# A change to a kernel

A Trainium2 kernel in raw Bass. Each change is traced through the code before it is run; then its result is given, and at the end why.

## The inputs

From the reference program:

~~~python
kernel_name = 'mk_prb_d1_jaxref_r4_7ad9c8'
~~~

The reference program's inputs, by name, type and shape:

~~~text
L0_attn_x: float32 [4, 1024, 256]
L0_attn_qkv_w: float32 [256, 768]
L0_attn_qkv_b: float32 [768]
L0_attn_rq_w: float32 [256, 64]
L0_attn_rq_b: float32 [64]
L0_attn_rkv_w: float32 [256, 128]
L0_attn_rkv_b: float32 [128]
L0_attn_rout_w: float32 [64, 256]
L0_attn_rout_b: float32 [256]
L0_attn_out_w: float32 [256, 256]
L0_attn_out_b: float32 [256]
L0_attn_gl_w: float32 [16, 1]
L0_attn_gr_w: float32 [16, 1]
L0_ffn_gate_w: float32 [64, 256]
L0_ffn_gate_bias: float32 [64]
L0_ffn_We_gate: float32 [64, 256, 128]
L0_ffn_We_up: float32 [64, 256, 128]
L0_ffn_We_down: float32 [64, 128, 256]
L0_ffn_Ws_gate: float32 [256, 128]
L0_ffn_Ws_up: float32 [256, 128]
L0_ffn_Ws_down: float32 [128, 256]
~~~

## The kernel

This version passes the check below. Parts that the changes do not touch are left out, as marked.

~~~python
from contextlib import ExitStack
import concourse.bass as bass
import concourse.mybir as mybir
from concourse.alu_op_type import AluOpType as ALU
ACT = mybir.ActivationFunctionType
AX_X = mybir.AxisListType.X
F32 = mybir.dt.float32
I32 = mybir.dt.int32
U32 = mybir.dt.uint32
BF16 = mybir.dt.bfloat16
P = 128
B, S, D = 4, 1024, 256
T = B * S
NB = T // P
BPS = S // P
DC = D // P
H, HD = 16, 16
HPC = P // HD
NPAIR = H // 2
LD, LH = 64, 4
LHD = LD // LH
VA = HD + 2
NLAT = 64
CH = S // NLAT
LPB = P // CH
PPC = NPAIR // DC
E, F, K = 64, 128, 8
G, TG = 8, 4
EPG = E // G
SCALE = 2.5
TILES = (T * K + E * (P - 1)) // P // 4 * 4 + 4
SLOTS = TILES * P
PAIRS = TILES // 2
PE_ROUND = 8
XS, YS = 4, 2
NX = 4
XN = 8
PER = NB // NX
HALF = NB // 2
MIX = 5
QT = -(-TILES // P)
RING = 8
WE = 3 * D
ROWS = 4
ROUND = 2.0 ** 23
MANY = 9
ZROWS = 4
FIRST_ROUND = 2
FILL = 3e38
EPS = 1e-5
NEG = -1e30
FLOOR = -1e20
TINY = 1e-30
def build(nc, A, out):
    with ExitStack() as ctx:
        def sb(name, shape, dt=F32):
            return ctx.enter_context(nc.sbuf_tensor(name, shape, dt))
        def ps(name, shape):
            return ctx.enter_context(nc.psum_tensor(name, shape, F32))
        def sem(name):
            return ctx.enter_context(nc.semaphore(name))
        x_all = sb("x_all", [P, NB, D])
        xT_all = sb("xT_all", [P, NB, DC, P])
        wqk = sb("wqk", [P, DC, 2 * D])
        wv = sb("wv", [P, DC, H, HD + 1])
        wrq = sb("wrq", [P, DC, 2 * LD])
        wrkv = sb("wrkv", [P, DC, 2 * LD])
        wout = sb("wout", [P, DC, D])
        wrout = sb("wrout", [P, D + H])
        wsg = sb("wsg", [P, DC, F])
        wsu = sb("wsu", [P, DC, F])
        wsd = sb("wsd", [F, D])
# ... lines 73 to 96 left out
        ra_t, rb_t, scores_t, sc_t = (table(n) for n in (0, 1, 3, 4))
        assert RING * WE <= 3 * NB * E
        ring_gu = shared_mem[:, 0:RING * 2 * D].rearrange("p (r c n) -> p r c n", r=RING, c=DC)
        ring_d = shared_mem[:, RING * 2 * D:RING * WE].rearrange("p (r n) -> p r n", r=RING)
        rows_in = shared_mem[:, 0:ROWS * K * D].rearrange("p (j k d) -> p j k d", j=ROWS, k=K)
        gbias = sb("gbias", [P, E])
        lower = sb("lower", [P, G, G])
        before = sb("before", [P, P], BF16)
# ... lines 105 to 120 left out
        ends_row = sb("ends_row", [1, E], I32)
        x_out_st = sb("x_out_st", [P, 2, D])
        idx_st = sb("idx_st", [P, ROWS, K], U32)
        xTs = sb("xTs", [P, DC, P])
        qz = sb("qz", [P, DC, HPC, P])
# ... lines 126 to 148 left out
        met = sb("met", [1, 4])
# ... lines 150 to 241 left out
        remote_ready = sem("remote_ready")
        remote_kept = sem("remote_kept")
        mix_steps = sem("mix_steps")
        z_ready = sem("z_ready")
        tz_ready = sem("tz_ready")
        local_kept = sem("local_kept")
        mixed_ready = sem("mixed_ready")
        mixed_turned = sem("mixed_turned")
        mixedT_ready = sem("mixedT_ready")
        out_ready = sem("out_ready")
        acc_done = sem("acc_done")
        stored = sem("stored")
        blocks_begun = sem("blocks_begun")
        cleared = sem("cleared")
        zeros_ready = sem("zeros_ready")
        route_steps = sem("route_steps")
        sel_ready = sem("sel_ready")
        ranks_ready = sem("ranks_ready")
        slots_ready = sem("slots_ready")
        tiles_ready = sem("tiles_ready")
        experts_known = sem("experts_known")
        words_ready = sem("words_ready")
        ranks_kept = sem("ranks_kept")
        scatter_in = [sem(f"scatter_in{j}") for j in range(2)]
        scattered = [sem(f"scattered{j}") for j in range(2)]
        weights_in = [sem(f"weights_in{j}") for j in range(2)]
        experts_ready = sem("experts_ready")
        pairs_done = sem("pairs_done")
        xs_in = [sem(f"xs_in{j}") for j in range(XS)]
        xs_turned = sem("xs_turned")
        xsT_ready = sem("xsT_ready")
        wt_ready = sem("wt_ready")
        gu_ready = sem("gu_ready")
        silu_ready = sem("silu_ready")
        h_ready = sem("h_ready")
        y_kept = sem("y_kept")
        y_out = [sem(f"y_out{j}") for j in range(YS)]
        idx_ready = sem("idx_ready")
        rows_ready = [sem(f"rows_ready{j}") for j in range(ROWS)]
        rows_landed = sem("rows_landed")
        weights_kept = sem("weights_kept")
        combine_steps = sem("combine_steps")
        combined = sem("combined")
        slot_rows = nc.dram_tensor("slot_rows", (SLOTS, D), F32, kind="Internal").ap()
        slot_outs = nc.dram_tensor("slot_outs", (SLOTS, D), F32, kind="Internal").ap()
        xn_tiles = nc.dram_tensor("xn_tiles", (NB, P, D), F32, kind="Internal").ap()
        slot_pairs = slot_rows.rearrange("(u a p) d -> u p a d", a=2, p=P)
        out_pairs = slot_outs.rearrange("(u a p) d -> u p a d", a=2, p=P)
        xt = A["L0_attn_x"].rearrange("b (t p) d -> p (b t) d", p=P)
        yt = out.rearrange("b (t p) d -> p (b t) d", p=P)
        rows = lambda w: w.rearrange("(c p) n -> p c n", p=P)
        col = lambda b, n: b.rearrange("(c p) -> p c", p=n)
        W_ALL = 16 * 20
        block = ctx.enter_context(nc.Block())
        @block.sync
        def _(sp):
            def load_x(n):
                t = slice(n * PER, (n + 1) * PER)
                sp.dma_start(x_all[:, t, :], xt[:, t, :]).then_inc(x_in[n], 16)
            load_x(0)
            sp.dma_start(gate_rows, A["L0_ffn_gate_w"]).then_inc(gate_in, 16)
            for n in range(1, NX):
                load_x(n)
            spread = lambda v: v.partition_broadcast(P)
            with nc.allow_non_contiguous_dma("biases, one value a partition"):
                sp.dma_start(gbias[:], spread(A["L0_ffn_gate_bias"])).then_inc(gate_in, 16)
                for dst, src in (
# ... lines 309 to 320 left out
                    (brq[0:LD, :], col(A["L0_attn_rq_b"], LD)),
                    (brq[LD:2 * LD, :], col(A["L0_attn_rq_b"], LD)),
                    (brk[:], col(A["L0_attn_rkv_b"], P)),
                    (brv[:], spread(A["L0_attn_rkv_b"][LD:2 * LD])),
                    (bout[:], spread(A["L0_attn_out_b"])),
                    (gl[:], spread(A["L0_attn_gl_w"].rearrange("d a -> (d a)"))),
                    (gr[:], spread(A["L0_attn_gr_w"].rearrange("d a -> (d a)"))),
                ):
                    sp.dma_start(dst, src).then_inc(w_in, 16)
                sp.wait_ge(wrout_cleared, 1)
                sp.dma_start(wrout[LD:LD + 1, 0:D], A["L0_attn_rout_b"].rearrange("(a d) -> a d", a=1)).then_inc(w_in, 16)
            for i in range(NB):
                sp.wait_ge(xn_staged, i + 1)
                sp.dma_start(xn_tiles[i], xn_st[:, i % XN, :]).then_inc(xn_out[i % XN], 16)
            clear = slot_rows.rearrange("(n p r) d -> n p (r d)", p=P, r=ZROWS)
            sp.wait_ge(zeros_ready, 1)
            with sp.Fori(0, SLOTS // (P * ZROWS)) as n:
                sp.dma_start(clear[n], zeros).then_inc(cleared, 16)
            sp.wait_ge(tiles_ready, 1)
            with nc.allow_non_contiguous_dma("a column to a row"):
                for q in range(QT):
                    sp.dma_start(expert_row[0:1, q * P:(q + 1) * P], tile_ei[:, q:q + 1]).then_inc(experts_known, 16)
            def stage_scatter(j, i, first):
                if not first:
                    sp.wait_ge(scattered[j], 16 * K * i)
                sp.dma_start(x_out_st[:, j, :], xn_tiles[2 * i + j]).then_inc(scatter_in[j], 16)
            sp.wait_ge(slots_ready, 1)
            for j in range(XN):
                sp.wait_ge(xn_out[j], 16 * (NB // XN))
            for j in range(2):
                stage_scatter(j, 0, True)
            with sp.Fori(1, NB // 2) as g:
                for j in range(2):
                    stage_scatter(j, g, False)
            for j in range(2):
                sp.wait_ge(scattered[j], 16 * K * NB // 2)
            sp.wait_ge(probs_turned, HALF * NPAIR)
            sp.wait_ge(masked, 2 * HALF * NPAIR)
            sp.wait_ge(probs, 2 * HALF * NPAIR)
            def load_pair(j, g, first):
                u = g * XS + j
                if not first:
                    sp.wait_ge(xs_turned, u - XS + 1)
                sp.dma_start(xs[:, j, :, :], slot_pairs[u]).then_inc(xs_in[j], 16)
            def store_pair(j, u):
                sp.wait_ge(y_kept, u + 1)
                sp.dma_start(out_pairs[u], ys[:, j % YS, :, :]).then_inc(y_out[j % YS], 16)
            for j in range(XS):
                load_pair(j, 0, True)
            with sp.Fori(1, PAIRS // XS) as g:
                for j in range(XS):
                    load_pair(j, g, False)
                    store_pair(j, (g - 1) * XS + j)
            for j in range(XS):
                store_pair(j, PAIRS - XS + j)
            for j in range(YS):
                sp.wait_ge(y_out[j], 16 * (PAIRS // YS))
            with sp.Fori(0, NB) as i:
                sp.wait_ge(combined, i + 1)
                sp.wait_ge(acc_done, i + 1)
                sp.dma_start(yt[:, i, :], x_all[:, i, :]).then_inc(stored, 16)
            sp.wait_ge(stored, 16 * NB)
        @block.gpsimd
        def _(pool):
            steps = 0
            def after(ins):
                nonlocal steps
                steps += 1
                ins.then_inc(pool_order, 1)
                pool.wait_ge(pool_order, steps)
            def fill(v, value, tests):
                for pattern, base, mult, op in tests:
                    after(nc.gpsimd.affine_select(out=v, in_=v, compare_op=op, fill=value, base=base,
                                                  pattern=pattern, channel_multiplier=mult))
# ... lines 395 to 398 left out
            after(nc.gpsimd.memset(eps[:], EPS))
            pool.sem_inc(ident_ready, 1)
            nc.gpsimd.memset(zeros, 0.0).then_inc(zeros_ready, 1)
            after(nc.gpsimd.memset(ones[:], 1.0))
# ... lines 403 to 430 left out
            pool.wait_ge(w_in, W_ALL)
            nc.gpsimd.tensor_scalar(brk[:], brk[:], float(CH), None, ALU.mult).then_inc(brk_ready, 1)
            def gate_column(dst, src, g, n):
                by_head = lambda x: x.rearrange("p (h d) -> p h d", d=HD)
                prod = by_head(gate_mul[:, 0:n * HD])
                after(nc.gpsimd.tensor_tensor(prod, by_head(src), g[:].unsqueeze(1).broadcast_to([P, n, HD]), ALU.mult))
                half = HD // 2
                while half > 1:
                    after(nc.gpsimd.tensor_tensor(prod[:, :, 0:half], prod[:, :, 0:half], prod[:, :, half:2 * half], ALU.add))
                    half //= 2
                after(nc.gpsimd.tensor_tensor(dst, prod[:, :, 0], prod[:, :, 1], ALU.add))
# ... lines 442 to 446 left out
            gate_column(wrout[:, D:D + H], wrout[:, 0:D], gr, H)
            pool.sem_inc(gate_cols, 1)
            with pool.Fori(0, NB // 2) as g:
                for j in range(2):
                    i = g * 2 + j
                    pool.wait_ge(xn_staged, i + 1)
                    pool.wait_ge(consts, 1)
                    nc.gpsimd.tensor_tensor(x_all[:, i, :], x_all[:, i, :], bout[:], ALU.add).then_inc(x_biased, 1)
            def stage_indices(j, t, n):
                pool.sem_inc(blocks_begun, 1)
                nc.gpsimd.tensor_copy(idx_st[:, j, :], slot_idx[:, t, :]).then_inc(idx_ready, 1)
            def load_expert(j, e, first):
                if not first:
                    end = pool.value_load(ends_row[0:1, bass.ds(e - RING, 1)], min_val=1, max_val=PAIRS + 1)
                    pool.wait_ge(pairs_done, end)
                r = e % RING
                pool.dma_start(ring_gu[:, r, :, 0:F], rows(A["L0_ffn_We_gate"][e])).then_inc(weights_in[j], 16)
                pool.dma_start(ring_gu[:, r, :, F:2 * F], rows(A["L0_ffn_We_up"][e])).then_inc(weights_in[j], 16)
                pool.dma_start(ring_d[:, r, :], A["L0_ffn_We_down"][e]).then_inc(weights_in[j], 16)
            def announce(j, g):
                pool.wait_ge(weights_in[j], 48 * (g + 1))
                pool.sem_inc(experts_ready, 1)
            def scatter(j, g, first=False, last=False):
                i = ROWS * g + j
                if not last:
                    if not first:
                        pool.wait_ge(scattered[(j + 1) % 2], 16 * K * ((ROWS // 2) * g + (j - 3) // 2 + 1))
                    stage_indices((j + 1) % ROWS, i + 1, i + 1)
                pool.wait_ge(scatter_in[j % 2], 16 * ((ROWS // 2) * g + j // 2 + 1))
                pool.wait_ge(idx_ready, i + 1)
                pool.sem_inc(blocks_begun, 1)
                for k in range(K):
                    pool.indirect_dma_start(slot_rows, bass.IndirectOffsetOnAxis(ap=idx_st[:, j, k:k + 1], axis=0),
                                            x_out_st[:, j % 2, :], None).then_inc(scattered[j % 2], 16)
            pool.wait_ge(slots_ready, 1)
            load_expert(0, 0, True)
            load_expert(1, 1, True)
            with pool.Fori(1, RING // 2) as g:
                for j in range(2):
                    announce(j, g - 1)
                    load_expert(j, 2 * g + j, True)
            pool.wait_ge(cleared, 16 * (SLOTS // (P * ZROWS)))
            pool.wait_ge(acc_done, FIRST_ROUND)
            stage_indices(0, 0, 0)
            for j in range(ROWS):
                scatter(j, 0, first=j < 3)
            with pool.Fori(1, NB // ROWS - 1) as g:
                for j in range(ROWS):
                    scatter(j, g)
            for j in range(ROWS):
                scatter(j, NB // ROWS - 1, last=j == ROWS - 1)
            with pool.Fori(RING // 2, E // 2) as g:
                for j in range(2):
                    announce(j, g - 1)
                    load_expert(j, 2 * g + j, False)
            for j in range(2):
                announce(j, E // 2 - 1)
            def announce_rows(j, g):
                pool.wait_ge(rows_ready[j], 16 * K * (g + 1))
                pool.sem_inc(rows_landed, 1)
            def gather(j, g, first=False, last=False):
                i = ROWS * g + j
                if not last:
                    if not first:
                        pool.wait_ge(rows_ready[(j + 1) % ROWS], 16 * K * (g + (j + 1) // ROWS))
                    stage_indices((j + 1) % ROWS, i + 1, NB + i + 1)
                if isinstance(g, int) and g == 0:
                    pool.wait_ge(idx_ready, NB + i + 1)
                    pool.sem_inc(blocks_begun, 1)
                else:
                    pool.wait_ge(combined, i - ROWS + 1)
                    pool.sem_inc(blocks_begun, 1)
                    pool.wait_ge(idx_ready, NB + i + 1)
                    pool.sem_inc(blocks_begun, 1)
                for k in range(K):
                    pool.indirect_dma_start(rows_in[:, j, k, :], None, slot_outs,
                                            bass.IndirectOffsetOnAxis(ap=idx_st[:, j, k:k + 1], axis=0)
                                            ).then_inc(rows_ready[j], 16)
                if not (isinstance(g, int) and i == 0):
                    announce_rows((j - 1) % ROWS, g + (j - 1) // ROWS)
            for j in range(2):
                pool.wait_ge(scattered[j], 16 * K * (NB // 2))
            for j in range(YS):
                pool.wait_ge(y_out[j], 16 * (PAIRS // YS))
            pool.wait_ge(weights_kept, 1)
            stage_indices(0, 0, NB)
            for j in range(ROWS):
                gather(j, 0, first=j < ROWS - 1)
            with pool.Fori(1, NB // ROWS - 1) as g:
                for j in range(ROWS):
                    gather(j, g)
            for j in range(ROWS):
                gather(j, NB // ROWS - 1, last=j == ROWS - 1)
            announce_rows(ROWS - 1, NB // ROWS - 1)
        @block.tensor
        def _(pe):
            mm = nc.tensor.matmul
            pe.wait_ge(gate_in, 32)
            pe.wait_ge(ident_ready, 1)
            for c in range(DC):
                last = nc.tensor.transpose(psM[:, c * E:(c + 1) * E], gate_rows[:, c * P:(c + 1) * P], ident[0:E, 0:E])
            last.then_inc(gw_turned, 1)
            pe.wait_ge(gw_ready, 1)
            def turn_x(m):
                pe.wait_ge(xn_staged, 2 * m + 2)
                if m >= 4:
                    pe.wait_ge(xT_kept, m - 3)
                for n in range(2):
                    for c in range(DC):
                        last = nc.tensor.transpose(turn_banks[m % 4][:, (n * DC + c) * P:(n * DC + c + 1) * P],
                                                   xn_st[:, (2 * m + n) % XN, c * P:(c + 1) * P], ident[:])
                last.then_inc(xn_turned, 1)
            def route(m):
                pe.wait_ge(xT_kept, m + 1)
                for i in (2 * m, 2 * m + 1):
                    for c in range(DC):
                        last = mm(logit_banks[i // PER][:, i % PER * E:(i % PER + 1) * E], xT_all[:, i, c, :], gateT[:, c, :],
                                  start=(c == 0), stop=(c == DC - 1))
                last.then_inc(logits, 1)
# ... lines 566 to 574 left out
            for n in range(4):
                mm((psS[:, n, :] if n < 2 else psT[:, n - 2, :]), before[:], sel_flat[:, n * 512:(n + 1) * 512], start=True, stop=True)
            for n, bank in enumerate((psQ, psV, psM, psO)):
                last = mm(bank[:], ones[:], sel_flat[:, n * 512:(n + 1) * 512], start=True, stop=True)
            last.then_inc(ranks_ready, 1)
            pe.wait_ge(ranks_kept, 1)
            pe.wait_ge(gate_cols, 1)
            def project_qk(i, nth):
                pe.wait_ge(xT_staged, i + 1)
                if nth:
                    pe.wait_ge(hs_ready, i)
                for m in range(2 * DC):
                    for c in range(DC):
                        last = mm(psQ[:, m * P:(m + 1) * P], wqk[:, c, m * P:(m + 1) * P], xTs[:, c, :],
                                  start=(c == 0), stop=(c == DC - 1))
                last.then_inc(qk_ready, 1)
            def project_v(i, nth):
                if nth > 1:
                    pe.wait_ge(acc_done, i - 1)
                if nth:
                    pe.wait_ge(v_kept, DC * i)
                    pe.wait_ge(rq_kept, i)
                for c in range(DC):
                    mm(psV[:, 0:D + H], xTs[:, c, :], wv[:, c].rearrange("p h d -> p (h d)"), start=(c == 0), stop=(c == DC - 1))
                for c in range(DC):
                    last = mm(psV[:, D + H:D + H + P], wrq[:, c, :], xTs[:, c, :], start=(c == 0), stop=(c == DC - 1))
                last.then_inc(v_ready, 1)
            def shared(i):
                pe.wait_ge(q_kept, DC * (i + 1))
                pe.wait_ge(k_kept, DC * (i + 1))
                for n, w in enumerate((wsg, wsu)):
                    for c in range(DC):
                        last = mm(psQ[:, n * P:(n + 1) * P], w[:, c, :], xTs[:, c, :], start=(c == 0), stop=(c == DC - 1))
                last.then_inc(sh_ready, 1)
            def turn_mixed(i, live):
                pe.wait_ge(mixed_ready, i + 1)
                if live:
                    pe.wait_ge(v_kept, DC * (i + 2))
                    pe.wait_ge(rq_kept, i + 2)
                else:
                    pe.wait_ge(acc_done, i)
                for c in range(DC):
                    last = nc.tensor.transpose(psV[:, c * P:(c + 1) * P],
                                               mixed[:].rearrange("p h d -> p (h d)")[:, c * P:(c + 1) * P], ident[:])
                last.then_inc(mixed_turned, 1)
            def out_project(i):
                pe.wait_ge(mixedT_ready, i + 1)
                pe.wait_ge(hs_kept, i + 1)
                for c in range(DC):
                    mm(psV[:, D:2 * D], mixedT[:, c, :], wout[:, c, :], start=(c == 0), stop=False)
                mm(psV[:, D:2 * D], hsT[:], wsd[:], start=False, stop=True).then_inc(out_ready, 1)
            def scores(i, p, nth):
                n = i * NPAIR + p
# ... lines 628 to 633 left out
                for par in range(2):
                    last = mm(psS[:, p % 2, par * 2 * P:(par + 1) * 2 * P], qz[:, c, (p % PPC) * 2 + par, :], kT[:, :, c, :],
                              start=True, stop=True)
                last.then_inc(s_ready, 1)
            def turn_probs(i, p, nth):
                n = i * NPAIR + p
                pe.wait_ge(probs, 2 * n + 2)
                if p >= 2 or nth:
                    pe.wait_ge(prT_ready, n - 1)
                for par in range(2):
                    for half in range(2):
                        last = nc.tensor.transpose(psT[:, p % 2, (2 * par + half) * P:(2 * par + half + 1) * P],
                                                   pr[:, p % 4, par, half * P:(half + 1) * P], ident[:])
                last.then_inc(probs_turned, 1)
# ... lines 648 to 659 left out
            def latent_kv(i, nth):
                pe.wait_ge(pooled, i + 1)
                if nth:
                    pe.wait_ge(remote_kept, i)
                for c in range(DC):
                    mm(psM[:, 0:NLAT], wrkv[:, c, :], pooledT[:, c, 0, :], start=(c == 0), stop=(c == DC - 1))
                for c in range(DC):
                    last = mm(psM[:, NLAT:NLAT + LD], pooledT[:, c, :, :].rearrange("p a n -> p (a n)"), wrkv[:, c, LD:2 * LD],
                              start=(c == 0), stop=(c == DC - 1))
                last.then_inc(lat_kv, 1)
            def latent_scores(i):
                pe.wait_ge(rk_kept, 3 * i + 3)
                pe.wait_ge(rq_kept, i + 1)
                mm(psM[:, 0:LH * NLAT], rqT[:], rkz[:].rearrange("p h n -> p (h n)"), start=True, stop=True).then_inc(lat_s, 1)
            def latent_turn(i):
                pe.wait_ge(lat_p, i + 1)
                flat = lpr[:].rearrange("p h n -> p (h n)")
                for n in range(2):
                    last = nc.tensor.transpose(psM[:, n * P:(n + 1) * P], flat[:, n * P:(n + 1) * P], ident[:])
                last.then_inc(lat_turned, 1)
            def latent_values(i):
                pe.wait_ge(lprT_ready, i + 1)
                for n in range(LH // 2):
                    last = mm(psM[:, 2 * n * (LHD + 1):2 * (n + 1) * (LHD + 1)], lprT[:, n, :],
                              rv[:, 2 * n:2 * n + 2, :].rearrange("p h d -> p (h d)"), start=True, stop=True)
                last.then_inc(lat_o, 1)
            def latent_out_turn(i):
                pe.wait_ge(lat_kept, i + 1)
                nc.tensor.transpose(psM[:, 0:P], lat[:], ident[:]).then_inc(lat_oT, 1)
            def latent_project(i):
                pe.wait_ge(latT_ready, i + 1)
                mm(psM[:, D - H:2 * D], latT[:], wrout[:], start=True, stop=True).then_inc(remote_ready, 1)
            def body(i, nth, live=True, tail=True, last_tail=True, ahead=True):
                for s in range(NPAIR):
                    if live:
# ... lines 695 to 725 left out
            def attention(start):
                nth = min(start, 2)
                project_qk(start, nth)
                body(start, nth, tail=False, last_tail=False)
                body(start + 1, max(nth, 1), last_tail=False)
                with pe.Fori(start + 2, start + HALF - 1) as i:
                    body(i, 2)
                body(start + HALF - 1, 2, ahead=False)
                body(start + HALF, 2, live=False)
                out_project(start + HALF - 1)
            def turn_tiles(j, u, turn, first):
                pe.wait_ge(xs_in[j], 16 * (turn + 1))
                if not first:
                    pe.wait_ge(xsT_ready, u - 1)
                for a in range(2):
                    for c in range(DC):
                        last = nc.tensor.transpose(psT[:, j % 2, (a * DC + c) * P:(a * DC + c + 1) * P],
                                                   xs[:, j, a, c * P:(c + 1) * P], ident[:])
                last.then_inc(xs_turned, 1)
            def experts_of(u):
                word = pe.value_load(pair_row[0:1, bass.ds(u, 1)], min_val=0, max_val=E * E - 1)
                return word % E, word // E
            def gate_up(j, u, first):
                if not first:
                    pe.wait_ge(h_ready, u - 1)
                pe.wait_ge(xsT_ready, u + 1)
                pe.wait_ge(wt_ready, u + 1)
                for a in range(2):
                    for n in range(2):
                        for c in range(DC):
                            last = mm(psS[:, j % 2, (2 * a + n) * P:(2 * a + n + 1) * P], wt[j % 2][:, a, c, n * F:(n + 1) * F],
                                      xsT[:, j % 2, a, c, :], start=(c == 0), stop=(c == DC - 1))
                last.then_inc(gu_ready, 1)
            def down(j, u, experts, first):
                pe.wait_ge(h_ready, u + 1)
                if not first:
                    pe.wait_ge(y_kept, u - 1)
                for a, e in enumerate(experts):
                    last = mm((psM, psO)[j % 2][:, a * D:(a + 1) * D], hT[:, j % 2, a, :], ring_d[:, e % RING, :],
                              start=True, stop=True)
                last.then_inc(pairs_done, 1)
            def round_of(g, first, final):
                u = g * PE_ROUND
                before = None if first else experts_of(u - 1)
                now = experts_of(u)
                for j in range(PE_ROUND):
                    more = not (final and j == PE_ROUND - 1)
                    if more:
                        turn_tiles((j + 1) % XS, u + j + 1, g * (PE_ROUND // XS) + (j + 1) // XS, first and j == 0)
                    if before:
                        down((j - 1) % XS, u + j - 1, before, first and j <= 2)
                    after = experts_of(u + j + 1) if more else None
                    if more:
                        gate_up((j + 1) % XS, u + j + 1, first and j == 0)
                    before, now = now, after
                return before
            def experts():
                turn_tiles(0, 0, 0, True)
                gate_up(0, 0, True)
                round_of(0, True, False)
                with pe.Fori(1, PAIRS // PE_ROUND - 1) as g:
                    round_of(g, False, False)
                last = round_of(PAIRS // PE_ROUND - 1, False, True)
                down(XS - 1, PAIRS - 1, last, False)
            attention(0)
            pe.wait_ge(words_ready, 1)
            pe.sem_inc(pairs_done, 1)
            experts()
            attention(HALF)
        @block.scalar
        def _(act):
            def keep_std(n):
                t = slice(n * PER, (n + 1) * PER)
                act.wait_ge(mv_done, 7 * (n + 1))
                nc.scalar.activation(std[:, t], var[:, t], ACT.Sqrt, bias=eps[:]).then_inc(std_done, 1)
            def keep_xT(m):
                act.wait_ge(xn_turned, m + 1)
                nc.scalar.copy(xT_all[:, 2 * m:2 * m + 2, :, :].rearrange("p n c t -> p (n c t)"), turn_banks[m % 4]).then_inc(xT_kept, 1)
            def keep_scores(n):
                act.wait_ge(logits, PER // 2 * (n + 1))
                nc.scalar.activation(scores_t[:, n * PER:(n + 1) * PER, :].rearrange("p t e -> p (t e)"), logit_banks[n],
                                     ACT.Sigmoid).then_inc(score_ready, 1)
# ... lines 808 to 821 left out
            def keep_k(i, c, nth):
                act.wait_ge(qk_ready, i + 1)
                if c > 0:
                    act.wait_ge(q_kept, DC * (i + 1))
                if nth:
                    act.wait_ge(s_ready, NPAIR * (i - 1) + PPC * (c + 1))
                act.wait_ge(consts, 1)
                nc.scalar.activation(kT[:, bass.ds(i % 2, 1), c, :].rearrange("p a t -> p (a t)"), psQ[:, (DC + c) * P:(DC + c + 1) * P], ACT.Identity,
                                     bias=bqk[:, DC + c:DC + c + 1]).then_inc(k_kept, 1)
            def keep_oa(i, nth):
                act.wait_ge(pv_pair, NPAIR * (i + 1))
                if nth:
                    act.wait_ge(mix_steps, MIX * i)
                nc.scalar.copy(oa[:].rearrange("p h d -> p (h d)"), psO[:, 0:H * VA]).then_inc(o_kept, 1)
            def keep_remote(i, nth):
                act.wait_ge(remote_ready, i + 1)
                if nth:
                    act.wait_ge(mixed_ready, i)
                nc.scalar.copy(remote_z[:], psM[:, D - H:2 * D]).then_inc(remote_kept, 1)
            def gate_tanh(i):
                act.wait_ge(z_ready, i + 1)
                nc.scalar.activation(tz[:], z[:], ACT.Tanh, scale=0.5).then_inc(tz_ready, 1)
            def keep_mixedT(i, nth):
                act.wait_ge(mixed_turned, i + 1)
                if nth:
                    act.wait_ge(out_ready, i)
                nc.scalar.copy(mixedT[:].rearrange("p c t -> p (c t)"), psV[:, 0:D]).then_inc(mixedT_ready, 1)
            def shared_tanh(i, nth):
                act.wait_ge(sh_ready, i + 1)
                if nth:
                    act.wait_ge(hs_ready, i)
                nc.scalar.activation(tg[:], psQ[:, 0:P], ACT.Tanh, scale=0.5).then_inc(tg_ready, 1)
            act.wait_ge(ranks_kept, 1)
            def exps(i, p, nth):
                n = i * NPAIR + p
                if p >= 4 or nth:
                    act.wait_ge(probs_turned, n - 3)
                for par in range(2):
                    act.wait_ge(masked, 2 * n + par + 1)
                    nc.scalar.activation(pr[:, p % 4, par, :], sm[:, p % 4, par, :], ACT.Exp,
                                         bias=nmax[:, p % 4, par:par + 1], scale=-1.0).then_inc(probs, 1)
            def keep_prT(i, p, nth):
                n = i * NPAIR + p
                act.wait_ge(probs_turned, n + 1)
                if p >= 2 or nth:
                    act.wait_ge(pv_pair, n - 1)
                nc.scalar.copy(prT[:, p % 2].rearrange("p a b t -> p (a b t)"), psT[:, p % 2, :]).then_inc(prT_ready, 1)
            def latent_exp(i, nth):
                act.wait_ge(lat_neg, i + 1)
                if nth:
                    act.wait_ge(lat_turned, i)
                nc.scalar.activation(lpr[:], lneg[:], ACT.Exp, scale=-1.0).then_inc(lat_p, 1)
            def keep_lprT(i):
                act.wait_ge(lat_turned, i + 1)
                nc.scalar.copy(lprT[:].rearrange("p a t -> p (a t)"), psM[:, 0:2 * P]).then_inc(lprT_ready, 1)
            def keep_latT(i):
                act.wait_ge(lat_oT, i + 1)
                nc.scalar.copy(latT[:], psM[:, 0:P]).then_inc(latT_ready, 1)
            def keep_hs(i, nth):
                act.wait_ge(hs_ready, i + 1)
                if nth:
                    act.wait_ge(out_ready, i)
                nc.scalar.copy(hsT[:], hs[:]).then_inc(hs_kept, 1)
            def body(i, nth, live=True, tail=True, ahead=True):
                for s in range(NPAIR):
                    if s == 0 and live:
# ... lines 888 to 913 left out
            def attention(start):
                nth = min(start, 2)
                keep_k(start, 0, nth)
                body(start, nth, tail=False)
                body(start + 1, max(nth, 1))
                with act.Fori(start + 2, start + HALF - 1) as i:
                    body(i, 2)
                body(start + HALF - 1, 2, ahead=False)
                body(start + HALF, 2, live=False)
            def keep_tiles(j, u, first):
                act.wait_ge(xs_turned, u + 1)
                if not first:
                    act.wait_ge(gu_ready, u - 1)
                nc.scalar.copy(xsT[:, j % 2].rearrange("p a c t -> p (a c t)"), psT[:, j % 2, :]).then_inc(xsT_ready, 1)
            def silu(j, u, first):
                act.wait_ge(gu_ready, u + 1)
                if not first:
                    act.wait_ge(h_ready, u - 1)
                nc.scalar.activation(sgT[:, j % 2, :, :], psS[:, j % 2, :].rearrange("p (a n) -> p a n", a=2)[:, :, 0:P],
                                     ACT.Silu).then_inc(silu_ready, 1)
            def keep_weights(j, u, first):
                if not first:
                    act.wait_ge(gu_ready, u - 1)
                for a in range(2):
                    e = act.value_load(expert_row[0:1, bass.ds(2 * u + a, 1)], min_val=0, max_val=E - 1)
                    act.wait_ge(experts_ready, e + 1)
                    last = nc.scalar.copy(wt[j % 2][:, a, :, :], ring_gu[:, e % RING, :, :])
                last.then_inc(wt_ready, 1)
            def step(j, g, nth, final):
                u = g * XS + j
                if not final:
                    keep_weights((j + 1) % XS, u + 1, nth == 0)
                silu(j, u, nth < 2)
                if not final:
                    keep_tiles((j + 1) % XS, u + 1, nth == 0)
            def experts():
                act.wait_ge(experts_known, 16 * QT)
                keep_weights(0, 0, True)
                keep_tiles(0, 0, True)
                for j in range(XS):
                    step(j, 0, j, False)
                with act.Fori(1, PAIRS // XS - 1) as g:
                    for j in range(XS):
                        step(j, g, MANY, False)
                for j in range(XS):
                    step(j, PAIRS // XS - 1, MANY, j == XS - 1)
# ... lines 960 to 968 left out
        def _(dve):
            v = nc.vector
            def measure(n):
# ... lines 972 to 979 left out
                dve.wait_ge(mv_done, 7 * n + 3)
                v.tensor_scalar(mean[:, t], mean[:, t], 0.5, None, ALU.mult).then_inc(mv_done, 1)
                v.tensor_tensor(mdif[:, t], mdif[:, t], mdif[:, t], ALU.mult).then_inc(mv_done, 1)
                v.tensor_scalar(var[:, t], var[:, t], 1.0 / D, None, ALU.mult).then_inc(mv_done, 1)
                dve.wait_ge(mv_done, 7 * n + 6)
                v.scalar_tensor_tensor(var[:, t], mdif[:, t], 0.25, var[:, t], ALU.mult, ALU.add).then_inc(mv_done, 1)
            def normalise(n):
                t = slice(n * PER, (n + 1) * PER)
                dve.wait_ge(std_done, n + 1)
                v.reciprocal(rstd[:, t], std[:, t]).then_inc(rstd_done, 1)
                dve.wait_ge(rstd_done, n + 1)
                for i in range(n * PER, (n + 1) * PER):
                    if i >= XN:
                        dve.wait_ge(xn_turned, (i - XN) // 2 + 1)
                        dve.wait_ge(xn_out[i % XN], 16 * (i // XN))
                    v.tensor_scalar(xn_st[:, i % XN, :], x_all[:, i, :], mean[:, i:i + 1], rstd[:, i:i + 1],
                                    ALU.subtract, ALU.mult).then_inc(xn_staged, 1)
            def keep_biased(n):
                dve.wait_ge(score_ready, n + 1)
                t = slice(n * PER, (n + 1) * PER)
                v.tensor_tensor(sc_t[:, t, :], scores_t[:, t, :], gbias[:].unsqueeze(1).broadcast_to([P, PER, E]),
                                ALU.add).then_inc(scores_kept, 1)
# ... lines 1002 to 1016 left out
            def bcast(ap, n, at):
                return ap.unsqueeze(at).broadcast_to([*ap.shape[:at], n, *ap.shape[at:]])
            n_route = 0
            def then(ins):
                nonlocal n_route
                n_route += 1
                ins.then_inc(route_steps, 1)
                dve.wait_ge(route_steps, n_route)
# ... lines 1025 to 1099 left out
            then(v.tensor_reduce(tile_e[:], tile_cmp[:], AX_X, ALU.add))
            ts(tile_ei[:], tile_e[:], float(E - 1), None, ALU.min).then_inc(tiles_ready, 1)
            then(tt(sc_t, sc_t, upto, ALU.add))
            then(tt(sc_t, sc_t, bcast(base, NB, 1), ALU.add))
# ... lines 1104 to 1106 left out
            then(last)
            ts(slot_idx[:], slot8[:], 1.0, None, ALU.subtract).then_inc(slots_ready, 1)
            def slot_weights(t, n, places):
                for k in places:
                    v.scalar_tensor_tensor(small[:, n * 2 + k // 4, (k % 4) * E:(k % 4 + 1) * E], sc_t[:, t, :], slot8[:, t, k:k + 1],
                                           scores_t[:, t, :], ALU.is_equal, ALU.mult, accum_out=w8[:, t, k:k + 1])
            def stage(i, nth):
                if nth:
                    dve.wait_ge(sh_ready, i)
                v.tensor_copy(xTs[:], xT_all[:, i, :, :]).then_inc(xT_staged, 1)
            def pool_chunks(i, blk, nth):
                if nth:
                    dve.wait_ge(lat_kv, i)
                dve.wait_ge(xT_staged, i + 1)
                src = xTs[:].rearrange("p c (n t) -> p c n t", t=CH)
                v.tensor_reduce(pooledT[:, :, 0, bass.ds(blk * LPB, LPB)], src, AX_X, ALU.add).then_inc(pool_sums, 1)
                dve.wait_ge(pool_sums, i + 1)
                v.tensor_copy(pooledT[:, :, 1, :], pooledT[:, :, 0, :]).then_inc(pooled, 1)
            def stage_mask(i, blk, nth):
                which = (blk + BPS - 1) // BPS + blk % 2
                if not isinstance(which, int):
                    which = dve.snap(which)
                if nth:
                    dve.wait_ge(masked, 2 * NPAIR * i)
                v.tensor_copy(mask[:], masks[:, bass.ds(which, 1), :].rearrange("p a t -> p (a t)")).then_inc(masks_staged, 1)
                dve.wait_ge(masks_staged, i + 1)
            def mix_step(ins, i, n):
                ins.then_inc(mix_steps, 1)
                return i * MIX + n
# ... lines 1136 to 1147 left out
            def mix(i):
                dve.wait_ge(tz_ready, i + 1)
                dve.wait_ge(mix_steps, i * MIX + 5)
                v.scalar_tensor_tensor(dif[:], bcast(tz[:], HD, 2), 1.0, dif[:], ALU.add, ALU.mult).then_inc(gdif_ready, 1)
                dve.wait_ge(gdif_ready, i + 1)
                v.scalar_tensor_tensor(mixed[:], dif[:], 0.5, remote, ALU.mult, ALU.add).then_inc(mixed_ready, 1)
            def keep_q(i, c, nth):
                if c == 0:
                    dve.wait_ge(k_kept, DC * i + 1)
                if nth:
                    dve.wait_ge(s_ready, NPAIR * (i - 1) + PPC * (c + 1))
                v.scalar_tensor_tensor(qz[:, c, :, :], bcast(psQ[:, c * P:(c + 1) * P], HPC, 1), bqk[:, c:c + 1],
                                       bcast(own_head[:], P, 2), ALU.add, ALU.mult).then_inc(q_kept, 1)
            def keep_v(i, c, nth):
                dve.wait_ge(v_ready, i + 1)
                if nth:
                    dve.wait_ge(pv_pair, NPAIR * (i - 1) + PPC * (c + 1))
                heads = slice(c * HPC, (c + 1) * HPC)
                v.tensor_tensor(va[:, bass.ds(i % 2, 1), heads, 0:HD + 1].rearrange("p a h d -> p (a h) d"), psV[:, 0:D + H].rearrange("p (h d) -> p h d", h=H)[:, heads, :],
                                bv[:, heads, :], ALU.add).then_inc(v_kept, 1)
            def keep_rq(i, nth):
                if nth:
                    dve.wait_ge(lat_s, i)
                v.tensor_scalar(rqT[:], psV[:, D + H:D + H + P], brq[:], None, ALU.add).then_inc(rq_kept, 1)
            def keep_rkv(i):
                dve.wait_ge(lat_kv, i + 1)
                v.scalar_tensor_tensor(rkz[:], bcast(psM[:, 0:NLAT], LH, 1), brk[:], bcast(rk_head[:], NLAT, 2),
                                       ALU.add, ALU.mult).then_inc(rk_kept, 1)
                for par in range(2):
                    r = slice(par * NLAT, (par + 1) * NLAT)
                    v.scalar_tensor_tensor(rv[r, par::2, 0:LHD],
                                           psM[r, NLAT:NLAT + LD].rearrange("p (h d) -> p h d", h=LH)[:, par::2, :], 1.0 / CH,
                                           brv[r, :].rearrange("p (h d) -> p h d", h=LH)[:, par::2, :],
                                           ALU.mult, ALU.add).then_inc(rk_kept, 1)
            def latent_max(i, blk):
                seen = blk * -LPB + (BPS - 1) * LPB
                if not isinstance(seen, int):
                    seen = dve.snap(seen)
                dve.wait_ge(lat_s, i + 1)
                v.tensor_tensor(lsm[:], psM[:, 0:LH * NLAT].rearrange("p (h n) -> p h n", h=LH), bcast(lat_wide[:, bass.ds(seen, NLAT)], LH, 1),
                                ALU.add).then_inc(lat_steps, 1)
                dve.wait_ge(lat_steps, 4 * i + 1)
                v.tensor_reduce(lmax[:], lsm[:], AX_X, ALU.max).then_inc(lat_steps, 1)
                dve.wait_ge(lat_steps, 4 * i + 2)
                v.scalar_tensor_tensor(lneg[:], bcast(lmax[:], NLAT, 2), FLOOR, lsm[:], ALU.max, ALU.subtract).then_inc(lat_neg, 1)
            def latent_out(i):
                dve.wait_ge(lat_o, i + 1)
                lo = psM[:, 0:LH * (LHD + 1)].rearrange("p (h d) -> p h d", h=LH)
                v.tensor_scalar(lden[:], lo[:, :, LHD], TINY, None, ALU.max).then_inc(lat_steps, 1)
                dve.wait_ge(lat_steps, 4 * i + 3)
                v.reciprocal(lrec[:], lden[:]).then_inc(lat_steps, 1)
                dve.wait_ge(lat_steps, 4 * i + 4)
                v.tensor_tensor(lat[:, 0:LD].rearrange("p (h d) -> p h d", h=LH), lo[:, :, 0:LHD], bcast(lrec[:], LHD, 2),
                                ALU.mult).then_inc(lat_kept, 1)
            def keep_shared(i, nth):
                dve.wait_ge(tg_ready, i + 1)
                v.scalar_tensor_tensor(sg[:], tg[:], 1.0, psQ[:, 0:P], ALU.add, ALU.mult).then_inc(sh_steps, 1)
                dve.wait_ge(sh_steps, i + 1)
                if nth:
                    dve.wait_ge(hs_kept, i)
                v.scalar_tensor_tensor(hs[:], sg[:], 0.5, psQ[:, P:2 * P], ALU.mult, ALU.mult).then_inc(hs_ready, 1)
            def accumulate(i):
                dve.wait_ge(out_ready, i + 1)
                v.tensor_tensor(x_all[:, i, :], psV[:, D:2 * D], x_all[:, i, :], ALU.add).then_inc(acc_done, 1)
            def mask_pair(i, p, nth):
                n = i * NPAIR + p
                dve.wait_ge(s_ready, n + 1)
                if p >= 4 or nth:
                    dve.wait_ge(probs, 2 * (n - 3))
                v.memset(met[:, p % 4:p % 4 + 1], 0.0)
                for par in range(2):
                    v.tensor_tensor_reduce(sm[:, p % 4, par, :], psS[:, p % 2, par * 2 * P:(par + 1) * 2 * P],
                                           mask[:], -1.0, -FLOOR, ALU.add, ALU.min,
                                           nmax[:, p % 4, par:par + 1]).then_inc(masked, 1)
            def body(i, blk, nth, live=True, tail=True, ahead=True, last_tail=True, next_blk=None, combining=False):
                if live:
                    stage_mask(i, blk, nth)
# ... lines 1225 to 1254 left out
            def combine(t, j, terms):
                for k in terms:
                    if k == 0:
                        dve.wait_ge(rows_landed, t + 1)
                    else:
                        dve.wait_ge(combine_steps, (K - 1) * t + k)
                    row = rows_in[:, bass.ds(j, 1), k, :].rearrange("p a d -> p (a d)")
                    ins = v.scalar_tensor_tensor(x_all[:, t, :], row, w8[:, t, k:k + 1], x_all[:, t, :], ALU.mult, ALU.add)
                    ins.then_inc(combine_steps if k < K - 1 else combined, 1)
# ... lines 1264 to 1282 left out
            def make_h(j, u, first):
                dve.wait_ge(silu_ready, u + 1)
                if not first:
                    dve.wait_ge(pairs_done, u)
                v.tensor_tensor(hT[:, j % 2, :, :], psS[:, j % 2, :].rearrange("p (a n) -> p a n", a=2)[:, :, P:2 * P],
                                sgT[:, j % 2, :, :], ALU.mult).then_inc(h_ready, 1)
            def keep_y(j, u, turn, first):
                dve.wait_ge(pairs_done, u + 2)
                if not first:
                    dve.wait_ge(y_out[j % YS], 16 * turn)
                v.tensor_copy(ys[:, j % YS, :, :].rearrange("p a d -> p (a d)"), (psM, psO)[j % 2][:]).then_inc(y_kept, 1)
            def step(j, g, nth):
                u = g * XS + j
                make_h(j, u, nth < 2)
                if nth > 0:
                    keep_y((j - 1) % XS, u - 1, 2 * g + (j + 1) // YS - 1, nth <= 2)
# ... lines 1299 to 1324 left out
_INS = ['L0_attn_x', 'L0_attn_qkv_w', 'L0_attn_qkv_b', 'L0_attn_rq_w', 'L0_attn_rq_b', 'L0_attn_rkv_w', 'L0_attn_rkv_b',
# ... lines 1326 to 1328 left out
def kernel(**inputs):
# ... lines 1330 to 1334 left out
    for name in _INS:
        arrays[f"in_{name}"] = np.ascontiguousarray(inputs[name])
        aps[name] = nc.dram_tensor(f"in_{name}", arrays[f"in_{name}"].shape, F32, kind="ExternalInput").ap()
    out = nc.dram_tensor("out", (B, S, D), F32, kind="ExternalOutput").ap()
# ... lines 1339 to 1342 left out
~~~

## The check

Each version is built for the chip and then run in the instruction-level simulator with its race detector on. The run must end, and the outputs must be finite and agree with the reference within bounds. A version can fail by a data race, a semaphore race, a deadlock, NaN or inf, wrong values, a read of memory that it has not written, or a refusal by the build. The simulator fills memory that was never written with NaN and refuses most reads of bytes that still belong to an earlier tile.

## Change 1, to the kernel above

~~~diff
--- before.py
+++ after.py
@@ -45,7 +45,7 @@
 ROUND = 2.0 ** 23
 MANY = 9
 ZROWS = 4
-FIRST_ROUND = 2
+LANES = 2
 FILL = 3e38
 EPS = 1e-5
 NEG = -1e30
@@ -263,7 +263,7 @@
         words_ready = sem("words_ready")
         ranks_kept = sem("ranks_kept")
         scatter_in = [sem(f"scatter_in{j}") for j in range(2)]
-        scattered = [sem(f"scattered{j}") for j in range(2)]
+        scattered = [[sem(f"scattered{j}_{k}") for k in range(LANES)] for j in range(2)]
         weights_in = [sem(f"weights_in{j}") for j in range(2)]
         experts_ready = sem("experts_ready")
         pairs_done = sem("pairs_done")
@@ -277,7 +277,7 @@
         y_kept = sem("y_kept")
         y_out = [sem(f"y_out{j}") for j in range(YS)]
         idx_ready = sem("idx_ready")
-        rows_ready = [sem(f"rows_ready{j}") for j in range(ROWS)]
+        rows_ready = [[sem(f"rows_ready{j}_{k}") for k in range(LANES)] for j in range(ROWS)]
         rows_landed = sem("rows_landed")
         weights_kept = sem("weights_kept")
         combine_steps = sem("combine_steps")
@@ -342,7 +342,8 @@
                     sp.dma_start(expert_row[0:1, q * P:(q + 1) * P], tile_ei[:, q:q + 1]).then_inc(experts_known, 16)
             def stage_scatter(j, i, first):
                 if not first:
-                    sp.wait_ge(scattered[j], 16 * K * i)
+                    for lane in range(LANES):
+                        sp.wait_ge(scattered[j][lane], 16 * (K // LANES) * i)
                 sp.dma_start(x_out_st[:, j, :], xn_tiles[2 * i + j]).then_inc(scatter_in[j], 16)
             sp.wait_ge(slots_ready, 1)
             for j in range(XN):
@@ -353,7 +354,8 @@
                 for j in range(2):
                     stage_scatter(j, g, False)
             for j in range(2):
-                sp.wait_ge(scattered[j], 16 * K * NB // 2)
+                for lane in range(LANES):
+                    sp.wait_ge(scattered[j][lane], 16 * (K // LANES) * NB // 2)
             sp.wait_ge(probs_turned, HALF * NPAIR)
             sp.wait_ge(masked, 2 * HALF * NPAIR)
             sp.wait_ge(probs, 2 * HALF * NPAIR)
@@ -470,31 +472,38 @@
                 i = ROWS * g + j
                 if not last:
                     if not first:
-                        pool.wait_ge(scattered[(j + 1) % 2], 16 * K * ((ROWS // 2) * g + (j - 3) // 2 + 1))
+                        for lane in range(LANES):
+                            pool.wait_ge(scattered[(j + 1) % 2][lane], 16 * (K // LANES) * ((ROWS // 2) * g + (j - 3) // 2 + 1))
+                            pool.sem_inc(blocks_begun, 1)
                     stage_indices((j + 1) % ROWS, i + 1, i + 1)
                 pool.wait_ge(scatter_in[j % 2], 16 * ((ROWS // 2) * g + j // 2 + 1))
                 pool.wait_ge(idx_ready, i + 1)
                 pool.sem_inc(blocks_begun, 1)
                 for k in range(K):
+                    lane = k % LANES
+                    if k >= LANES:
+                        pool.wait_ge(scattered[j % 2][lane], 16 * ((K // LANES) * ((ROWS // 2) * g + j // 2) + k // LANES))
+                        pool.sem_inc(blocks_begun, 1)
+                    elif not (isinstance(g, int) and i == 0):
+                        pool.wait_ge(scattered[(j - 1) % 2][lane], 16 * (K // LANES) * ((ROWS // 2) * g + (j - 1) // 2 + 1))
+                        pool.sem_inc(blocks_begun, 1)
                     pool.indirect_dma_start(slot_rows, bass.IndirectOffsetOnAxis(ap=idx_st[:, j, k:k + 1], axis=0),
-                                            x_out_st[:, j % 2, :], None).then_inc(scattered[j % 2], 16)
+                                            x_out_st[:, j % 2, :], None).then_inc(scattered[j % 2][k % LANES], 16)
             pool.wait_ge(slots_ready, 1)
-            load_expert(0, 0, True)
-            load_expert(1, 1, True)
-            with pool.Fori(1, RING // 2) as g:
-                for j in range(2):
-                    announce(j, g - 1)
-                    load_expert(j, 2 * g + j, True)
             pool.wait_ge(cleared, 16 * (SLOTS // (P * ZROWS)))
-            pool.wait_ge(acc_done, FIRST_ROUND)
             stage_indices(0, 0, 0)
             for j in range(ROWS):
                 scatter(j, 0, first=j < 3)
+                for e in range(j * RING // ROWS, (j + 1) * RING // ROWS):
+                    load_expert(e % 2, e, True)
             with pool.Fori(1, NB // ROWS - 1) as g:
                 for j in range(ROWS):
                     scatter(j, g)
             for j in range(ROWS):
                 scatter(j, NB // ROWS - 1, last=j == ROWS - 1)
+            for j in range(2):
+                pool.wait_ge(weights_in[j], 48 * (RING // 2))
+            pool.sem_inc(experts_ready, RING - 2)
             with pool.Fori(RING // 2, E // 2) as g:
                 for j in range(2):
                     announce(j, g - 1)
@@ -502,13 +511,17 @@
             for j in range(2):
                 announce(j, E // 2 - 1)
             def announce_rows(j, g):
-                pool.wait_ge(rows_ready[j], 16 * K * (g + 1))
+                for lane in range(LANES):
+                    pool.wait_ge(rows_ready[j][lane], 16 * (K // LANES) * (g + 1))
+                    pool.sem_inc(blocks_begun, 1)
                 pool.sem_inc(rows_landed, 1)
             def gather(j, g, first=False, last=False):
                 i = ROWS * g + j
                 if not last:
                     if not first:
-                        pool.wait_ge(rows_ready[(j + 1) % ROWS], 16 * K * (g + (j + 1) // ROWS))
+                        for lane in range(LANES):
+                            pool.wait_ge(rows_ready[(j + 1) % ROWS][lane], 16 * (K // LANES) * (g + (j + 1) // ROWS))
+                            pool.sem_inc(blocks_begun, 1)
                     stage_indices((j + 1) % ROWS, i + 1, NB + i + 1)
                 if isinstance(g, int) and g == 0:
                     pool.wait_ge(idx_ready, NB + i + 1)
@@ -519,13 +532,21 @@
                     pool.wait_ge(idx_ready, NB + i + 1)
                     pool.sem_inc(blocks_begun, 1)
                 for k in range(K):
+                    lane = k % LANES
+                    if k >= LANES:
+                        pool.wait_ge(rows_ready[j][lane], 16 * ((K // LANES) * g + k // LANES))
+                        pool.sem_inc(blocks_begun, 1)
+                    elif not (isinstance(g, int) and i == 0):
+                        pool.wait_ge(rows_ready[(j - 1) % ROWS][lane], 16 * (K // LANES) * (g + (j - 1) // ROWS + 1))
+                        pool.sem_inc(blocks_begun, 1)
                     pool.indirect_dma_start(rows_in[:, j, k, :], None, slot_outs,
                                             bass.IndirectOffsetOnAxis(ap=idx_st[:, j, k:k + 1], axis=0)
-                                            ).then_inc(rows_ready[j], 16)
+                                            ).then_inc(rows_ready[j][k % LANES], 16)
                 if not (isinstance(g, int) and i == 0):
                     announce_rows((j - 1) % ROWS, g + (j - 1) // ROWS)
             for j in range(2):
-                pool.wait_ge(scattered[j], 16 * K * (NB // 2))
+                for lane in range(LANES):
+                    pool.wait_ge(scattered[j][lane], 16 * (K // LANES) * (NB // 2))
             for j in range(YS):
                 pool.wait_ge(y_out[j], 16 * (PAIRS // YS))
             pool.wait_ge(weights_kept, 1)
~~~

### Trace

1. The diff, hunk by hunk.
 - Constants: `FIRST_ROUND = 2` goes, `LANES = 2` comes.
 - `scattered` goes from 2 semaphores to 2x2, `rows_ready` from 4 to 4x2.
 - SP `stage_scatter` and SP's closing wait: one wait per lane at half the count.
 - Pool `scatter`: lane waits before index restaging; new waits before each indirect DMA; the increment goes to lane `k % LANES`.
 - Pool start: the first eight `load_expert` calls move into the first four scatters; their `announce` calls and `wait_ge(acc_done, FIRST_ROUND)` go. Two waits on `weights_in` and `sem_inc(experts_ready, RING - 2)` are added after the scatters.
 - Pool `announce_rows` and `gather`: the same lane scheme on `rows_ready`.
 - Pool's wait before gathering: per lane.

2. Constants. NB = 32, K = 8, ROWS = 4, K // LANES = 4. Each block puts 4 increments of 16 on each lane, so 64 a lane. `scattered[p][lane]` serves 16 blocks: total 1024. SP's close, `16 * (K // LANES) * NB // 2`, is 16*4*32//2 = 1024; Pool's `16 * (K // LANES) * (NB // 2)` is 1024. They agree.

3. Do the waits inside one scatter block ask for increments already issued? Block i = 4g+j has 2g + j//2 earlier blocks of its parity. For k >= 2 the wait is 16*(4*(2g + j//2) + k//2).
 - Block 0: k=2 waits lane 0 at 16, k=3 lane 1 at 16, k=4 at 32, k=7 lane 1 at 48. Each equals what k-2 brings the lane to.
 - Block 14 (g=3, j=2): seven earlier blocks, base 28; k=2 waits 16*29, with 28+1 issued.
 - Block 31 (g=7, j=3): base 60; k=7 waits 16*63, and k=5 was the 63rd on lane 1.
 No wait asks for a later increment.

4. The k < 2 arm waits `scattered[(j - 1) % 2][lane]` at 64*(2g + (j-1)//2 + 1).
 - j=0, g=1: (-1)//2 = -1, value 128 on parity 1: blocks 1 and 3 gave 128.
 - j=1, g=0: 64 on parity 0: block 0.
 - j=2, g=0: 64 on parity 1: block 1.
 - j=3, g=0: 128 on parity 0: blocks 0 and 2.
 Block 0 skips the arm because g and i are Python integers there. In the Fori g is not an int, so the arm is taken, and blocks 4 to 27 all have a predecessor. Every value is the full issued count, so each lane semaphore carries at most one unfinished increment. The Trainium skill warns that two DMAs sharing a semaphore can satisfy an intermediate count together; here a second DMA on a lane is issued only after the first reached its count.

5. Is `idx_st` rewritten while a scatter still reads it? `stage_indices((j + 1) % ROWS, ...)` reuses the slot of block i-3, of parity (j+1)%2. The lane waits are 64*(2g + (j-3)//2 + 1).
 - j=3, g=0: 64 on parity 0, block 0 done, slot 0 free.
 - j=0, g=1: (-3)//2 = -2, value 64 on parity 1: block 1, slot 1.
 - j=2, g=3: (-1)//2 = -1, value 384 on parity 1: six blocks, the last is 11, slot 3.
 Both lanes are waited for, so all eight DMAs of that block have finished.

6. SP: `stage_scatter(j, i)` waits 64*i on both lanes of parity j, which is blocks 0..i-1 of that parity, then reloads `x_out_st[:, j]`. Later scatters of that parity need `scatter_in[j]` from this reload, so the count cannot overshoot. No circle: Pool's block 2i+j needs this load, and the load needs only block 2i+j-2.

7. The removed `acc_done` wait: what did it order? It preceded only index staging and scatters. Staging reads `slot_idx`, closed by `pool.wait_ge(slots_ready, 1)`. Scatter reads `x_out_st`, closed by `scatter_in`, and writes `slot_rows`, whose clearing is closed by `cleared` at 16*80 = 1280 (SLOTS = 40960, over 512). PE and DVE attention touch none of these in the printed lines. The old expert loads stood above that wait and were never guarded by it.

8. Moved expert loads. For j = 0..3 the range j*2..j*2+1 gives e = 0..7, ring rows 0..7, each once. The ring ends at RING*WE = 6144 words = 3*2048, tables 0 to 2; `scores_t` and `sc_t` are tables 3 and 4, so `slot_weights` reads beyond it. The table work that precedes `slots_ready` remains ordered before the loads.

9. Can `weights_in` be met early? Four experts per semaphore, three DMAs each: 12*16 = 192, in flight together. The only wait then is `48 * (RING // 2)` = 192, the whole issued total, so no subset meets it. Next, `announce(j, 3)` waits 192 before expert 8 or 9 is loaded; at g=5 `announce(j, 4)` waits 240 = 192+48. Last, `announce(j, 31)` waits 1536 = 32*48.

10. `experts_ready`: the old prefix announced 2*3 = 6 before scattering. Now RING - 2 = 6 come after the scatters. At g=4 the two announces bring 7 and 8, then 2 per trip through g=31 make 62, then two more: 64. ACT's `wait_ge(experts_ready, e + 1)` for e=5 needs 6, and six experts have landed. In `load_expert` for e=8, `pairs_done` needs pairs using expert 0, which need `experts_ready` at least 1, and more where such a pair or the next one holds later experts: 7 is present. Could delaying the 6 past the scatters hang? Scatters wait on SP, clear, slots and indices only, none of which wait for ACT's expert phase.

11. Gather. For k >= 2 the wait on `rows_ready[j][lane]` is 16*(4g + k//2): g=0, k=2: 16; g=3, k=6: 16*15; g=7, k=7: 16*31, each the exact issued count. For k < 2 on slot (j-1)%4, 64*(g + (j-1)//4 + 1): j=0, g=1 gives 64 on slot 3, block 3; j=1, g=0 gives 64 on slot 0; j=3, g=7 gives 512 on slot 2. Restaging: j=3, g=0 waits slot 0 at 64; j=0, g=1 waits slot 1 at 64. `announce_rows` asks 64*(g+1) on both lanes, so `rows_landed` still means all eight rows landed. The `combined` wait for block i-4 stands before the DMAs; block i-4 was announced in gather i-3, so DVE can finish it.

12. Resources. Six more semaphores; the total is in left-out declarations, and 256 exist. The lane expressions add register work in Pool's Fori bodies; each new runtime wait is followed by `sem_inc(blocks_begun, 1)`, the file's existing form. Whether builder limits are met does not show. Up to 24 plain SWDGE loads may be pending; the skill names descriptor overflow on the Pool queue for complex patterns but gives no count deciding this. Another use of `FIRST_ROUND` in left-out lines is not visible.

13. Weighing. Every lane count equals the issued total at its wait, the totals close at 1024 and 512, and the removed wait guarded no printed access. The riskiest new access is the twelve unthrottled loads on each `weights_in`, closed by `pool.wait_ge(weights_in[j], 48 * (RING // 2))` at the full total. Residual doubt is builder limits. The forecast is that the check passes.

Verdict before the run: it passes the check (chance of passing: 84 in 100).

### Result

The version passed the check. It also gave the right result on a Trainium2 chip.

## Why change 1 passed

A near version failed with a semaphore race:

~~~text
SemaphoreRace: Pool (I-498) waits for semaphore $193 scattered0 >= 16, which can be met by Pool (I-493) (incremented it to 16) and also by Pool (I-496) (incremented it to 32): on hardware the wait may pass after either.
~~~

From that version to this one (the hunks that bear on the fault; 6 others are left out):

~~~diff
--- before.py
+++ after.py
@@ -264,5 +264,5 @@
         ranks_kept = sem("ranks_kept")
         scatter_in = [sem(f"scatter_in{j}") for j in range(2)]
-        scattered = [sem(f"scattered{j}") for j in range(2)]
+        scattered = [[sem(f"scattered{j}_{k}") for k in range(LANES)] for j in range(2)]
         weights_in = [sem(f"weights_in{j}") for j in range(2)]
         experts_ready = sem("experts_ready")
@@ -278,5 +278,5 @@
         y_out = [sem(f"y_out{j}") for j in range(YS)]
         idx_ready = sem("idx_ready")
-        rows_ready = [sem(f"rows_ready{j}") for j in range(ROWS)]
+        rows_ready = [[sem(f"rows_ready{j}_{k}") for k in range(LANES)] for j in range(ROWS)]
         rows_landed = sem("rows_landed")
         weights_kept = sem("weights_kept")
@@ -477,12 +481,13 @@
                 pool.sem_inc(blocks_begun, 1)
                 for k in range(K):
-                    if k >= IN_FLIGHT:
-                        pool.wait_ge(scattered[j % 2], 16 * (K * ((ROWS // 2) * g + j // 2) + k - IN_FLIGHT + 1))
+                    lane = k % LANES
+                    if k >= LANES:
+                        pool.wait_ge(scattered[j % 2][lane], 16 * ((K // LANES) * ((ROWS // 2) * g + j // 2) + k // LANES))
                         pool.sem_inc(blocks_begun, 1)
                     elif not (isinstance(g, int) and i == 0):
-                        pool.wait_ge(scattered[(j - 1) % 2], 16 * (K * ((ROWS // 2) * g + (j - 1) // 2 + 1) + k - IN_FLIGHT + 1))
+                        pool.wait_ge(scattered[(j - 1) % 2][lane], 16 * (K // LANES) * ((ROWS // 2) * g + (j - 1) // 2 + 1))
                         pool.sem_inc(blocks_begun, 1)
                     pool.indirect_dma_start(slot_rows, bass.IndirectOffsetOnAxis(ap=idx_st[:, j, k:k + 1], axis=0),
-                                            x_out_st[:, j % 2, :], None).then_inc(scattered[j % 2], 16)
+                                            x_out_st[:, j % 2, :], None).then_inc(scattered[j % 2][k % LANES], 16)
             pool.wait_ge(slots_ready, 1)
             pool.wait_ge(cleared, 16 * (SLOTS // (P * ZROWS)))
@@ -524,17 +533,19 @@
                     pool.sem_inc(blocks_begun, 1)
                 for k in range(K):
-                    if k >= IN_FLIGHT:
-                        pool.wait_ge(rows_ready[j], 16 * (K * g + k - IN_FLIGHT + 1))
+                    lane = k % LANES
+                    if k >= LANES:
+                        pool.wait_ge(rows_ready[j][lane], 16 * ((K // LANES) * g + k // LANES))
                         pool.sem_inc(blocks_begun, 1)
                     elif not (isinstance(g, int) and i == 0):
-                        pool.wait_ge(rows_ready[(j - 1) % ROWS], 16 * (K * (g + (j - 1) // ROWS + 1) + k - IN_FLIGHT + 1))
+                        pool.wait_ge(rows_ready[(j - 1) % ROWS][lane], 16 * (K // LANES) * (g + (j - 1) // ROWS + 1))
                         pool.sem_inc(blocks_begun, 1)
                     pool.indirect_dma_start(rows_in[:, j, k, :], None, slot_outs,
                                             bass.IndirectOffsetOnAxis(ap=idx_st[:, j, k:k + 1], axis=0)
-                                            ).then_inc(rows_ready[j], 16)
+                                            ).then_inc(rows_ready[j][k % LANES], 16)
                 if not (isinstance(g, int) and i == 0):
                     announce_rows((j - 1) % ROWS, g + (j - 1) // ROWS)
             for j in range(2):
-                pool.wait_ge(scattered[j], 16 * K * (NB // 2))
+                for lane in range(LANES):
+                    pool.wait_ge(scattered[j][lane], 16 * (K // LANES) * (NB // 2))
             for j in range(YS):
                 pool.wait_ge(y_out[j], 16 * (PAIRS // YS))
~~~

The easiest place to break is the count that throttles the indirect DMAs inside one block.

The near version kept two DMAs in flight on one semaphore. Its `IN_FLIGHT` is not printed; 2 fits the two increments in the message. For block 0 at `k = 2` it waited `16 * (K * ((ROWS // 2) * g + j // 2) + k - IN_FLIGHT + 1)` = 16 on `scattered[0]`, with `k = 0` and `k = 1` both issued onto it. The message shows this: `scattered0 >= 16` can be met by I-493 or by I-496. Mapping those ids to `k = 0` and `k = 1` is likely, not printed.

Here `.then_inc(scattered[j % 2][k % LANES], 16)` splits them. At `k = 2` lane 0 has only the increment of `k = 0`, so 16 has one source; `k = 3` likewise waits on lane 1. Across blocks, the `elif` arm waits for the previous block's full lane count, 64 per block, before `k = 0` and `k = 1`. No lane ever holds two unfinished DMAs. `rows_ready[j][k % LANES]` repeats this for the gathers.

The rule is the message's: a wait must not be meetable by an increment that it did not count and that is ordered neither after the wait nor after the increments it counted. The Trainium skill's DMA page agrees: one semaphore per in-flight slot.

The grouped expert loads share `weights_in[j]`, but are awaited at 192, their whole issued total.

The trace in hindsight. Steps 3, 4 and 11 decided it: one unfinished increment per lane.

Step 13, "Every lane count equals the issued total at its wait", is false for scatter's restaging waits. At `g = 3, j = 2` the wait is 384 on parity 1, while block 13 has brought the issued total to 448. It is harmless: block 12's `elif` arm had already waited for 384 before block 13 was issued.

Step 10, "Scatters wait on SP, clear, slots and indices only", omits their own `scattered` lane waits; these need only DMAs issued earlier.

Step 7, "It preceded only index staging and scatters", is too narrow: Pool's later expert loads and gathers also stood after that wait. They keep waits of their own, on `pairs_done` and `y_out`.

Steps 7, 8 and 12 leaned partly on left-out lines. The pass settles step 12's builder doubt, and the chip run gave the right result with the unthrottled loads.

To carry over. When a change lets several DMAs be in flight and waits for the oldest, check that at any intermediate wait each increment of its semaphore that the wait does not count is ordered after the wait or after the increments it counts, across block boundaries too, or that the wait asks for the whole issued total.
